# A change to a kernel

A Trainium2 kernel in raw Bass. Each change is traced through the code before it is run; then its result is given, and at the end why.

## The inputs

From the reference program:

~~~python
kernel_name = 'mk_flamingo_gated_d2_seqx_r8_7586e9'
~~~

The reference program's inputs, by name, type and shape:

~~~text
x: float32 [64, 64, 256]
ctx_512: float32 [64, 64, 64]
g_xattn: float32 [2]
g_ffn: float32 [2]
L0_ffn_gate_w: float32 [1024, 256]
L0_ffn_gate_b: float32 [1024]
L0_ffn_val_w: float32 [1024, 256]
L0_ffn_val_b: float32 [1024]
L0_ffn_out_w: float32 [256, 1024]
L0_ffn_out_b: float32 [256]
L1_xattn_Wq: float32 [2048, 256]
L1_xattn_w_kc_q: float32 [16, 128, 192]
L1_xattn_w_kc_kv: float32 [16, 128, 64]
L1_xattn_W_qr: float32 [16, 192, 64]
L1_xattn_W_kr: float32 [16, 64, 64]
L1_xattn_Wo: float32 [256, 2048]
L1_ffn_gate_w: float32 [8, 256]
L1_ffn_gate_b: float32 [8]
L1_ffn_bias: float32 [8]
L1_ffn_w1: float32 [8, 176, 256]
L1_ffn_b1: float32 [8, 176]
L1_ffn_w2: float32 [8, 256, 176]
L1_ffn_b2: float32 [8, 256]
~~~

## The kernel

This version passes the check below. Parts that the changes do not touch are left out, as marked.

~~~python
from contextlib import ExitStack
import numpy as np
import concourse.bass as bass
from concourse import mybir
ALU = mybir.AluOpType
ACT = mybir.ActivationFunctionType
AX = mybir.AxisListType
F32 = mybir.dt.float32
F16 = mybir.dt.float16
BF16 = mybir.dt.bfloat16
P = 128
BATCH, SEQ, D = 64, 64, 256
# ... lines 13 to 19 left out
EXPERTS, EH = 8, 176
EB = EXPERTS * EH // P
ROUND0 = 1536.0
MAGIC = float(2 ** 23 + 0x6600)
S_Q = 2.0 ** 6
S_X = 2.0 ** 8
# ... lines 26 to 33 left out
S_H = 2.0 ** 6
S_W2 = 2.0 ** 6
BIG = float(1.5 * 2 ** 23)
def tiles_loop(eng, depth, stages):
    def iteration(n, parity, static):
        for lag, stage in stages:
            t = n - lag
            if static and not 0 <= t < TILES:
                continue
            stage(t, (parity - lag) % 2, (not static) or t >= 2)
    first = depth + 2 + depth % 2
    for n in range(first):
        iteration(n, n % 2, True)
    with eng.Fori(first, TILES - 1, 2) as n:
        iteration(n, 0, False)
        iteration(n + 1, 1, False)
    for n in range(TILES, TILES + depth):
        iteration(n, n % 2, True)
def build(nc, d, out, last_phase=4):
    with ExitStack() as ctx:
        def sb(name, shape, dt=F32):
            return ctx.enter_context(nc.sbuf_tensor(name, shape, dt))
        def sem(name):
            return ctx.enter_context(nc.semaphore(name))
        xs = sb("xs", [P, TILES, D])
        ctx2 = sb("ctx2", [P, BATCH, CD])
        khT = sb("khT", [P, BATCH, SEQ], F16)
        klT = sb("klT", [P, BATCH, SEQ], F16)
        gT = sb("gT", [P, 4])
        graw = sb("graw", [P, 4])
        g3s = sb("g3s", [P, 2])
        idf = sb("idf", [P, P])
        id16 = sb("id16", [P, P], F16)
        idb = sb("idb", [P, P], BF16)
        part = sb("part", [P, 2])
        half = sb("half", [P, 1])
        kvmask = sb("kvmask", [P, 8])
        rowhalf = sb("rowhalf", [P, 2])
        lomask = sb("lomask", [P, 2, 8])
        wgv = sb("wgv", [P, 2, 2 * HID], BF16)
        wow = sb("wow", [P, 8, D], BF16)
        gam = sb("gam", [P, 4])
        bgv = sb("bgv", [P, 2, HID], BF16)
        bo = sb("bo", [P, D])
        wA = sb("wA", [P, 2, 2, HEADS1 * CD], F16)
        wB = sb("wB", [P, 2, PAIRS1, D], F16)
        cosT = sb("cosT", [P, 2, SEQ])
        sinT = sb("sinT", [P, 2, SEQ])
        cosN = sb("cosN", [P, 2, CD])
        sinN = sb("sinN", [P, 2, CD])
        sel1 = sb("sel1", [16, PAIRS1, P], BF16)
        selr = sb("selr", [48, PAIRS1, P], F16)
        cnt = sb("cnt", [P, PAIRS1, 16], F16)
        w1T = sb("w1T", [P, 2, 2, EXPERTS * EH], F16)
        w2T = sb("w2T", [P, 2, EB, D], F16)
        b1c = sb("b1c", [P, EB])
        gwT = sb("gwT", [P, 2, EXPERTS])
# ... lines 91 to 97 stand in the diff
        bank = [ctx.enter_context(nc.psum_tensor(f"bank{i}", [P, 512], F32)) for i in range(8)]
        class Arena:
            def __init__(self):
                self.at = 0
            def take(self, shape, dt=F32, rows=P):
                n = int(np.prod(shape))
                words = n if dt == F32 else (n + 1) // 2
                a = arena[0:rows, self.at:self.at + words]
                self.at += words + words % 2
                assert self.at <= ARENA
                if dt != F32:
                    a = a.bitcast(dt)
                names = "abcdef"[:len(shape)]
                if len(shape) > 1:
                    a = a.rearrange(f"p ({' '.join(names)}) -> p {' '.join(names)}",
                                    **dict(zip(names, shape)))
                return a
        class Norm:
            bn, agg, var, rstd, shift, xn = (sem(f"ln_{n}") for n in ("bn", "agg", "var", "rstd", "shift", "xn"))
            def __init__(self, ph, mem, scale):
                self.scale = scale
# ... lines 119 to 123 left out
        def held(eng, s, value):
            eng.wait_ge(s, value)
            eng.sem_inc(passed, 1)
        def stats(v, ln, t, p, used):
            if used:
                v.wait_ge(ln.shift, ln.base + t - 1)
            v.bn_stats(ln.stat[:, p, :], xs[:, t, :]).then_inc(ln.bn, 1)
            held(v, ln.bn, ln.base + t + 1)
            v.bn_aggr(ln.mv[:, p, :], ln.stat[:, p, :]).then_inc(ln.agg, 1)
            v.wait_ge(ln.agg, ln.base + t + 1)
            v.tensor_scalar(ln.ve[:, p, :], ln.mv[:, p, 1:2], EPS, ln.scale ** -2, ALU.add, ALU.mult).then_inc(ln.var, 1)
# ... lines 135 to 141 left out
        def normalise(ln, transposed):
            def f(t, p, used):
                a = nc.scalar
                if used:
                    held(a, transposed, t - 1)
                a.wait_ge(ln.shift, ln.base + t + 1)
                dst, src = ln.out[:, p, :], xs[:, t, :]
                if ln is ln1:
                    dst = dst.rearrange("n (g k i) -> n k g i", k=8, g=4)
                    src = src.rearrange("n (k g i) -> n k g i", k=8, g=4)
                a.activation(dst, src, ACT.Identity, scale=ln.rs[:, p, :], bias=ln.sh[:, p, :]).then_inc(ln.xn, 1)
            return f
        m0 = Arena()
        kTf = m0.take([BATCH, SEQ])
        sel1f = m0.take([PAIRS1, P], rows=16)
        sel3f = m0.take([EB, P], rows=24)
        selrf = m0.take([PAIRS1, P], rows=48)
# ... lines 159 to 162 left out
        dq_in = m0b.take([2, 2, 2, RR], rows=96)
        et_in = m0b.take([2, 2, CD], rows=RR)
        ckv_in = m0b.take([2, 2, CD])
        wo_in = m0b.take([2, 2, D])
        ysb = m0b.take([2, 2, D], rows=96)
        zsb = m0b.take([2, D], rows=RR)
# ... lines 169 to 171 left out
        wabs = m0c.take([3, 1])
        wqb = m0c.take([8 * D], BF16)
        rgam = m0c.take([4])
        ones_sum = m0c.take([P])
        bgf = m0c.take([2, HID])
        bgh = m0c.take([2, HID], BF16)
        m0d = Arena()
# ... lines 179 to 184 stand in the diff
        q_abs, q_sum, q_gam, q_rg, q_r1, q_r2, q_bf, q_tr, q_ev, q_bias = (
            sem(f"q_{n}") for n in ("abs", "sum", "gam", "rg", "r1", "r2", "bf", "tr", "ev", "bias"))
        m_ld = [sem("m_ld0"), sem("m_ld1")]
        m_y, m_ye, m_z, m_ze, m_a, m_ae, m_b, m_be = (
            sem(f"m_{n}") for n in ("y", "ye", "z", "ze", "a", "ae", "b", "be"))
        const_loads = [
            (graw[:, :], d["g"]), (idf[:, :], d["ident"]), (kvmask[:, :], d["kvmask"]), (rowhalf[:, :], d["rowhalf"]),
            (lomask[:, :, :], d["lomask"]), (sel1f, d["sel1"]), (sel3f, d["sel3"]), (selrf, d["selr"]), (cntf, d["cnt"]),
            (cosT[:, :, :], d["cosT"]), (sinT[:, :, :], d["sinT"]),
            (cosN[:, :, :], d["cosN"]), (sinN[:, :, :], d["sinN"]), (before[:, :, :], d["before"]),
# ... lines 195 to 201 stand in the diff
        m1 = Arena()
        ln1 = Norm(0, m1, S_Q)
        qA = m1.take([2, 2, 4, SEQ], F16)
        qB = m1.take([2, 2, 4, SEQ], F16)
        kA = m1.take([2, 2, 8, SEQ], F16)
        kB = m1.take([2, 2, 8, SEQ], F16)
        mx1 = m1.take([2, 2, 16])
# ... lines 209 to 213 left out
        (a_qt, a_qe, a_ql, a_kx, a_kb, a_p1, a_mx, a_mt, a_nm, a_s, a_exp, a_vx, a_pv, a_oe, a_o, a_rec, a_att,
# ... lines 215 to 217 left out
        D1 = 5
# ... lines 219 to 226 left out
        rqT = m2.take([2, P], BF16, rows=6)
# ... lines 228 to 250 left out
        nm3 = m3.take([2, P], BF16, rows=16)
        PTf = m3.take([2, 512])
        PT3 = m3.take([2, 2, 2, 512], F16)
        rs3 = m3.take([2, P], rows=16)
        rr3 = m3.take([2, P], F16, rows=48)
# ... lines 256 to 266 left out
        m4 = Arena()
        ln4 = Norm(3, m4, S_X)
        xT4 = m4.take([2, 2, 2, P], F16)
        sc4 = m4.take([2, 8])
        tm4 = m4.take([2, 8])
        gt = m4.take([2, 8, 8])
        eq = m4.take([2, 8, 8])
        rank = m4.take([2, 8])
        half4 = m4.take([2, 8])
        mid4 = m4.take([2, 1])
        dif4 = m4.take([2, 8])
        th4 = m4.take([2, 8])
        es4 = m4.take([2, 8])
        comb = m4.take([2, 8])
# ... lines 281 to 287 stand in the diff
        xo = m4.take([2, D])
        (e_tr, e_te, e_tl, e_hf, e_hh, e_sc, e_s1, e_rt, e_md, e_th, e_rk, e_cc, e_ct, e_cte, e_h, e_sl, e_cb2, e_hs, e_y, e_x, e_out) = (
             sem(f"e_{n}") for n in (
                 "tr", "te", "tl", "hf", "hh", "sc", "s1", "rt", "md", "th", "rk", "cc", "ct", "cte", "h", "sl", "cb2",
                 "hs", "y", "x", "out"))
        D4 = 5
        CHUNKS4 = [(0, 4), (4, 8), (8, EB)]
        block = ctx.enter_context(nc.Block())
        @block.sync
        def _(sp):
            for dst, src in const_loads:
                sp.dma_start(dst, src).then_inc(ld_const, 16)
            for r in range(2):
                sp.dma_start(kTf[64 * r:64 * r + 64], d["ctxT"]).then_inc(ld_kT, 16)
            for i, name in enumerate(("gw", "vw")):
                sp.dma_start(wraw[:, i, :], d[name].rearrange("(c p) i -> p c i", p=P)).then_inc(ld_w0, 16)
            sp.dma_start(wraw[:, 2, :], d["ow"].rearrange("(c p) i -> p c i", p=P)).then_inc(ld_w0, 16)
            sp.dma_start(xs[:, :, :], d["x"].rearrange("(t p) i -> p t i", p=P)).then_inc(ld_x, 16)
            for r in range(2):
                sp.dma_start(ctx2[64 * r:64 * r + 64], d["ctx"].rearrange("b t i -> t b i")).then_inc(ld_x, 16)
# ... lines 308 to 313 stand in the diff
                    sp.wait_ge(m_ae, i - 1)
                hs2 = bass.ts(i, 2)
                sp.dma_start(wq_in[:, p], d["Wq"][hs2].rearrange("h k i -> k h i")).then_inc(m_ld[p], 16)
                sp.dma_start(cq_in[:, p], d["Cq"][hs2].rearrange("h k q -> k h q")).then_inc(m_ld[p], 16)
                for h in range(2):
                    sp.dma_start(dq_in[:, p, h], d["Dq"][bass.ts(i, 2)][h].rearrange("(c q) r -> q c r", q=96)).then_inc(m_ld[p], 16)
                sp.dma_start(et_in[:, p], d["ET"][hs2].rearrange("h r i -> r h i")).then_inc(m_ld[p], 16)
                sp.dma_start(ckv_in[:, p], d["Ckv"][hs2].rearrange("h k i -> k h i")).then_inc(m_ld[p], 16)
                sp.dma_start(wo_in[:, p], d["WoT"][hs2].rearrange("h k o -> k h o")).then_inc(m_ld[p], 16)
            sp.wait_ge(k_lo, 1)
            sp.wait_ge(consts_done, 1)
            pair_weights(0, 0, False)
            pair_weights(1, 1, False)
            with sp.Fori(2, PAIRS1 - 1, 2) as i:
                pair_weights(i, 0, True)
                pair_weights(i + 1, 1, True)
            if last_phase >= 3:
                sp.wait_ge(f_x, TILES)
                def context(t, p, used):
                    if used:
                        sp.wait_ge(l_k2, t - 1)
                        sp.wait_ge(l_k1, t - 1)
                    for r in range(2):
                        rows = slice(64 * r, 64 * r + 64)
                        src = d["ctxT"][:, bass.ts(t, 2), :]
                        src2 = d["ctxTs"][:, bass.ts(t, 2), :]
                        sp.dma_start(kin[rows, p, 0], src).then_inc(l_kin[p], 16)
                        sp.dma_start(kin[rows, p, 1], src2).then_inc(l_kin[p], 16)
                tiles_loop(sp, 0, [(0, context)])
            ready = {1: a_x, 2: f_x, 3: l_x, 4: e_x}[last_phase]
            src = xs
            if last_phase < 4:
                for t in range(TILES):
                    sp.wait_ge(ready, t + 1)
                    sp.dma_start(out[bass.ts(t, P), :], src[:, t, :]).then_inc(e_out, 16)
            else:
                def store(t, p, used):
                    sp.wait_ge(e_x, t + 1)
                    sp.dma_start(out[bass.ts(t, P), :], xs[:, t, :]).then_inc(e_out, 16)
                tiles_loop(sp, 0, [(0, store)])
            sp.wait_ge(e_out, 16 * TILES)
        @block.gpsimd
        def _(g):
# ... lines 357 to 363 left out
                g.wait_ge(q_bias, 2 + 3 * n)
                g.tensor_copy(bgh, bgf).then_inc(q_bias, 1)
                g.wait_ge(q_bias, 3 + 3 * n)
                g.tensor_scalar(bgh, bgh, part[:, n:n + 1], None, ALU.mult).then_inc(q_bias, 1)
                g.wait_ge(q_bias, 4 + 3 * n)
                g.tensor_tensor(bgf, bgf, bgh, ALU.add).then_inc(q_bias, 1)
            g.wait_ge(q_bias, 8)
# ... lines 371 to 377 stand in the diff
            for p in range(2):
                g.tensor_copy(vx[:, p].rearrange("t n (k i) -> t n k i", k=2)[:, :, :, 8],
                              rowhalf[:, :].unsqueeze(1).broadcast_to([P, 8, 2])).then_inc(a_vz, 1)
            g.wait_ge(a_vz, 4)
            def a_keys(t, p, used):
                if used:
                    g.wait_ge(a_s, 4 * t - 4)
# ... lines 385 to 397 left out
            tiles_loop(g, D1, [(0, lambda t, p, u: rstd(g, ln1, t, p, u)), (3, a_values), (1, a_keys)])
            if last_phase >= 2:
                g.wait_ge(a_x, TILES)
                def f_rparts(t, p, used):
# ... lines 402 to 407 left out
                    g.tensor_tensor(rres[:, p, 0:1], r, rpart[:, p, 0:1], ALU.subtract).then_inc(f_rq, 1)
# ... lines 409 to 411 left out
                    g.tensor_tensor(rres[:, p, 1:2], rres[:, p, 0:1], rpart[:, p, 3:4], ALU.subtract).then_inc(f_rq, 1)
# ... lines 413 to 418 left out
                tiles_loop(g, D2, [(2, f_rparts), (0, lambda t, p, u: rstd(g, ln2, t, p, u)), (4, f_xbias)])
            if last_phase >= 3:
# ... lines 421 to 425 left out
                def l_keys(t, p, used):
# ... lines 427 to 438 left out
                    g.tensor_tensor(kbd[:, p, 1], flat, kbd[:, p, 0], ALU.subtract).then_inc(l_kb, 1)
                def l_values(t, p, used):
# ... lines 441 to 456 left out
                    g.tensor_tensor(vbd[:, p, 1], flat, vbd[:, p, 0], ALU.subtract).then_inc(l_vb, 1)
                tiles_loop(g, D3, [(0, lambda t, p, u: rstd(g, ln3, t, p, u)), (3, l_values), (1, l_keys)])
            if last_phase >= 4:
                tiles_loop(g, D4, [(0, lambda t, p, u: rstd(g, ln4, t, p, u))])
        @block.scalar
        def _(a):
# ... lines 463 to 465 left out
            a.activation(khT[:, :, :], kTf, ACT.Copy, scale=S_K).then_inc(k_hi, 1)
            for j in range(6):
# ... lines 468 to 475 left out
                a.activation(dst, src if j < 4 else src.rearrange("p (c i) -> p c i", c=4), ACT.Copy).then_inc(q_ev, 1)
            def pair_evac(i, p, used):
                for h in range(2):
                    a.wait_ge(m_y, 2 * i + h + 1)
                    a.activation(ysb[:, h, :, :], bank[0][0:96, :].rearrange("q (c i) -> q c i", c=2), ACT.Copy).then_inc(m_ye, 1)
                    a.wait_ge(m_z, 2 * i + h + 1)
                    a.activation(zsb[:, h, :], bank[1][0:RR, 0:D], ACT.Copy).then_inc(m_ze, 1)
                a.wait_ge(m_a, i + 1)
                a.activation(wA[:, 0, :, bass.ts(i, P)], bank[2][:, 0:2 * P].rearrange("p (c n) -> p c n", c=2),
                             ACT.Copy, scale=S_A).then_inc(m_ah, 1)
                a.wait_ge(m_b, i + 1)
# ... lines 487 to 496 stand in the diff
                    held(a, a_s, 4 * t - 4)
                a.activation(qB[64:80, p].rearrange("p b g n -> p b (g n)"),
                             bank[3][0:16, 0:2 * P].unsqueeze(1).broadcast_to([16, 2, 2 * P]),
                             ACT.Copy, scale=-1.0 / (S_Q * S_K)).then_inc(a_nm, 1)
            def a_exps(j):
                def f(t, p, used):
                    if used and j == 0:
                        held(a, a_pv, 4 * t - 4)
                    a.wait_ge(a_s, 4 * t + j + 1)
                    a.activation(PT1[:, p, j], bank[4 + j % 2][:, :], ACT.Exp, scale=8.0 ** -0.5 / (S_Q * S_K)).then_inc(a_exp, 1)
                return f
            def a_oevac(t, p, used):
                a.wait_ge(a_pv, 4 * t + 4)
                if used:
                    held(a, a_o, t - 1)
                a.activation(oT1[:, p].rearrange("p g n -> p (g n)"), bank[6][:, :], ACT.Copy).then_inc(a_oe, 1)
            def a_qevac(t, p, used):
                a.wait_ge(a_qt, t + 1)
                if used:
                    held(a, a_s, 4 * t - 4)
                src = bank[0][0:64, :].rearrange("p (g b n) -> p g b n", g=4, b=2)
# ... lines 518 to 524 stand in the diff
                def f_xevac(t, p, used):
                    a.wait_ge(f_tr, t + 1)
                    if used:
                        held(a, f_vp, 2 * t - 2)
                    a.activation(xqT[:, p], bank[0][:, 0:P].bitcast(F16).rearrange("p (c n) -> p c n", c=2),
                                 ACT.Copy, bias=-ROUND0)
                    a.activation(rqT[:, p], bank[7][0:6, 0:P // 2].bitcast(BF16), ACT.Copy).then_inc(f_xe, 1)
                def f_silu(j):
                    def f(t, p, used):
# ... lines 534 to 536 left out
                        a.activation(sil[:, p, j * 512:(j + 1) * 512], bank[1 + j][:, :], ACT.Silu, scale=sg[:, p, 0:1]).then_inc(f_sil, 1)
                    return f
                def f_hevac(t, p, used):
# ... lines 540 to 542 left out
                    a.activation(hqT[:, p], bank[5][:, :].bitcast(F16).rearrange("p (c n) -> p c n", c=8),
                                 ACT.Copy, bias=-ROUND0).then_inc(f_he, 1)
                tiles_loop(a, D2, [(3, f_silu(0)), (3, f_silu(1)), (4, f_hevac), (1, normalise(ln2, f_tr)), (2, f_xevac)])
            if last_phase >= 3:
                a.wait_ge(f_x, TILES)
                def l_tevac(t, p, used):
# ... lines 549 to 551 left out
                    a.activation(xT3[:, p, 0], bank[0][:, 0:2 * P].rearrange("p (c n) -> p c n", c=2), ACT.Copy).then_inc(l_te, 1)
                def l_qevac(j):
                    def f(t, p, used):
# ... lines 555 to 557 left out
                        a.activation(qa[:, p, 0, 4 * j:4 * j + 4], bank[1][:, :].rearrange("p (c n) -> p c n", c=4),
                                     ACT.Copy, scale=S_L / (S_X * S_A)).then_inc(l_qe, 1)
                    return f
                def l_nmax(t, p, used):
# ... lines 562 to 564 left out
                    a.activation(nm3[:, p], bank[3][0:16, 0:P], ACT.Copy, scale=-1.0, bias=S_P * S_L * S_K).then_inc(l_nm, 1)
                def l_exps(b):
                    def f(t, p, used):
# ... lines 568 to 572 left out
                        a.activation(PTf[:, b], bank[4][:, :], ACT.Exp, scale=1.0 / (S_L * S_K)).then_inc(l_exp, 1)
# ... lines 574 to 576 left out
                        a.activation(PT3[:, p, 0, b], PTf[:, b], ACT.Copy).then_inc(l_ph, 1)
                    return f
                def l_revac(b):
                    def f(t, p, used):
# ... lines 581 to 585 left out
                        a.activation(rb3[:, b], bank[6][:, :], ACT.Copy).then_inc(l_re, 1)
                    return f
                def l_chigh(b):
                    def f(t, p, used):
# ... lines 590 to 592 left out
                        a.activation(cT[:, p, 0, :, 64 * b:64 * b + 64], cf[:, p, b].rearrange("p (k n) -> p k n", k=8),
                                     ACT.Copy).then_inc(l_ch, 1)
                    return f
                tiles_loop(a, D3, [(2, l_qevac(0)), (3, l_nmax), (1, normalise(ln3, l_tr)), (3, l_exps(0)), (4, l_revac(0)), (4, l_revac(1)),
                                   (1, l_tevac), (4, l_chigh(0)), (2, l_qevac(1)), (3, l_exps(1)), (4, l_chigh(1))])
            if last_phase >= 4:
                a.wait_ge(l_x, TILES)
                def e_tevac(t, p, used):
                    a.wait_ge(e_tr, t + 1)
                    if used:
                        held(a, e_h, 3 * t - 3)
                    a.activation(xT4[:, p, 0], bank[0][:, 0:2 * P].rearrange("p (c n) -> p c n", c=2), ACT.Copy).then_inc(e_te, 1)
                def e_tanh(t, p, used):
                    a.wait_ge(e_rk, t + 1)
                    if used:
                        held(a, e_cc, 6 * t - 11)
                    a.activation(th4[:, p], dif4[:, p], ACT.Tanh).then_inc(e_th, 1)
                def e_ctev(t, p, used):
# ... lines 611 to 618 stand in the diff
                        if used and c == 0:
                            held(a, e_hf, 3 * t - 3)
                        a.wait_ge(e_h, 3 * t + c + 1)
                        for j in range(j0, j1):
                            last = a.activation(sh4[:, p, j * P:(j + 1) * P], bank[3 + (p + c) % 2][:, (j - j0) * P:(j - j0 + 1) * P],
# ... lines 624 to 630 stand in the diff
            pe.wait_ge(consts_done, 1)
            pe.wait_ge(q_abs, 3)
            pe.matmul(bank[2][:, 0:3], ones_sum, wabs.rearrange("p a b -> p (a b)"), start=True, stop=True).then_inc(q_sum, 1)
            for j in range(6):
                if j >= 2:
                    pe.wait_ge(q_ev, j - 1)
                dst = bank[j % 2][:, :].bitcast(BF16)
                if j < 4:
                    k, m = j // 2, j % 2
                    pe.wait_ge(q_bf, k + 1)
                    for c in range(8):
                        last = pe.transpose(dst[:, c * P:(c + 1) * P], wqb[:, c * D + m * P:c * D + (m + 1) * P], idb[:, :])
                else:
                    m = j - 4
                    pe.wait_ge(q_bf, 3)
                    for c in range(4):
                        for o in range(2):
                            last = pe.transpose(dst[:, c * D + o * P:c * D + (o + 1) * P],
                                                wqb[:, o * HID + (4 * m + c) * P:o * HID + (4 * m + c + 1) * P], idb[:, :])
# ... lines 650 to 689 left out
            def a_trans(t, p, used):
                held(pe, ln1.xn, ln1.base + t + 1)
# ... lines 692 to 697 left out
                q = ln1.out[:, p, :].rearrange("n (g c) -> n g c", g=4)
                for g in range(4):
                    last = pe.transpose(bank[0][0:64, g * P:(g + 1) * P], q[:, g], idf[:, :])
                last.then_inc(a_qt, 1)
# ... lines 702 to 714 left out
            def a_maxT(t, p, used):
# ... lines 716 to 720 left out
                for gp in range(2):
                    last = pe.transpose(bank[3][0:16, gp * P:(gp + 1) * P], mx1[:, p, gp, :], idf[:, :])
# ... lines 723 to 761 left out
            def a_outT(t, p, used):
# ... lines 763 to 767 left out
                for g in range(4):
                    last = pe.transpose(bank[7][:, g * P:(g + 1) * P], oT1[:, p, g], idf[:, :])
                last.then_inc(a_o, 1)
            tiles_loop(pe, D1, [(2, a_trans), (4, a_weighted(0)), (3, a_maxT), (4, a_weighted(1)), (4, a_weighted(2)),
                                (3, a_scores(0)), (3, a_scores(1)), (4, a_weighted(3)), (3, a_scores(2)), (3, a_scores(3)),
                                (2, a_pass1(0)), (2, a_pass1(1)), (4, a_outT), (2, a_pass1(2)), (2, a_pass1(3))])
            if last_phase >= 2:
                pe.wait_ge(a_x, TILES)
                def f_trans(t, p, used):
# ... lines 777 to 786 left out
                    pe.transpose(bank[7][0:6, 0:P // 2].bitcast(BF16), rpart[:, p, :], idb[:, :]).then_inc(f_tr, 1)
# ... lines 788 to 823 left out
                tiles_loop(pe, D2, [(3, f_prod(0, 0)), (3, f_prod(0, 1)), (4, f_htrans), (3, f_prod(1, 0)), (3, f_prod(1, 1)),
                                    (2, f_trans), (4, f_outp)])
            if last_phase >= 3:
                pe.wait_ge(f_x, TILES)
                def l_trans(t, p, used):
# ... lines 829 to 835 left out
                    for c in range(2):
                        last = pe.transpose(bank[0][:, c * P:(c + 1) * P], ln3.out[:, p, c * P:(c + 1) * P], idf[:, :])
# ... lines 838 to 870 left out
                def l_maxT(t, p, used):
# ... lines 872 to 877 left out
                    pe.transpose(bank[3][0:16, 0:P], mx3[:, p], idf[:, :]).then_inc(l_mt, 1)
# ... lines 879 to 950 left out
                tiles_loop(pe, D3, [(2, l_query(0)), (3, l_maxT), (4, l_sums), (5, l_outp(0)), (3, l_scores(0)), (2, l_pass1(0)),
# ... lines 952 to 954 left out
            if last_phase >= 4:
                pe.wait_ge(l_x, TILES)
                def e_trans(t, p, used):
                    held(pe, ln4.xn, ln4.base + t + 1)
# ... lines 959 to 963 left out
                    for c in range(2):
                        last = pe.transpose(bank[0][:, c * P:(c + 1) * P], ln4.out[:, p, c * P:(c + 1) * P], idf[:, :])
                    last.then_inc(e_tr, 1)
                def e_score(t, p, used):
# ... lines 968 to 972 left out
                        pe.wait_ge(e_s1, t)
                    for n, (xp, wp, c) in enumerate((xp, wp, c) for xp, wp in ((0, 0), (0, 1), (1, 0)) for c in range(2)):
                        last = pe.matmul(bank[1][:, 0:8], xT4[:, p, xp, c, :], gw16[:, wp, c, :], start=(n == 0), stop=(n == 5))
                    last.then_inc(e_sc, 1)
                def e_combT(t, p, used):
                    held(pe, e_cc, 6 * t + 6)
                    if used:
# ... lines 980 to 987 stand in the diff
                        if used:
                            held(pe, e_sl, 3 * t + c - 1)
                        elif 3 * t + c >= 2:
                            pe.wait_ge(e_sl, 3 * t + c - 1)
                        for j in range(j0, j1):
                            for n, (wp, xp, k) in enumerate((wp, xp, k) for wp, xp in ((0, 0), (0, 1), (1, 0)) for k in range(2)):
                                last = pe.matmul(bank[3 + (p + c) % 2][:, (j - j0) * P:(j - j0 + 1) * P], w1T[:, wp, k, j * P:(j + 1) * P],
                                                 xT4[:, p, xp, k, :], start=(n == 0), stop=(n == 5))
                        last.then_inc(e_h, 1)
                    return f
                def e_spread(c):
                    def f(t, p, used):
                        j0, j1 = CHUNKS4[c]
                        if c == 0:
                            held(pe, e_cte, t + 1)
                        if used:
                            held(pe, e_hf, 3 * t + c - 1)
                        elif 3 * t + c >= 2:
                            pe.wait_ge(e_hf, 3 * t + c - 1)
                        for j in range(j0, j1):
                            last = pe.matmul(bank[5 + (p + c) % 2][:, (j - j0) * P:(j - j0 + 1) * P], sel3[:, j, :], cT16[:, p],
                                             start=True, stop=True)
                        last.then_inc(e_cb2, 1)
                    return f
                def e_outp(t, p, used):
                    held(pe, e_hs, t + 1)
                    if used:
                        held(pe, e_x, t)
                    elif t:
# ... lines 1017 to 1025 stand in the diff
            v.memset(klT[64:128, :, :], S_Q * S_K)
            v.memset(ones_sum, 1.0)
            v.wait_ge(ld_const, N_CONST)
            v.tensor_tensor(gb8[:, 0, :], gb8[:, 0, :], gb8[:, 1, :], ALU.add)
            v.tensor_copy(id16[:, :], idf[:, :])
            v.tensor_copy(idb[:, :], idf[:, :])
            v.tensor_scalar(gw16[:, 0], gwT[:, :, :], S_W1, None, ALU.mult).then_inc(g_done, 1)
            v.wait_ge(g_done, 1)
            v.scalar_tensor_tensor(gw16[:, 1], gwT[:, :, :], S_W1, gw16[:, 0], ALU.mult, ALU.subtract).then_inc(g_done, 1)
# ... lines 1035 to 1039 left out
            v.scalar_tensor_tensor(klT[0:64, :, :], kTf[0:64], S_K, khT[0:64, :, :], ALU.mult, ALU.subtract).then_inc(k_lo, 1)
# ... lines 1041 to 1048 left out
            for k in range(3):
                v.tensor_scalar(wraw[:, k], wraw[:, k], rgam[:, k:k + 1], BIG, ALU.mult, ALU.add).then_inc(q_r1, 1)
                v.wait_ge(q_r1, k + 1)
                v.tensor_scalar(wraw[:, k], wraw[:, k], BIG, 1.0, ALU.subtract, ALU.min).then_inc(q_r2, 1)
# ... lines 1053 to 1056 left out
            def pair_evac(i, p, used):
                v.wait_ge(m_ah, i + 1)
                v.scalar_tensor_tensor(wA[:, 1, :, bass.ts(i, P)], bank[2][:, 0:2 * P].rearrange("p (c n) -> p c n", c=2),
                                       S_A, wA[:, 0, :, bass.ts(i, P)], ALU.mult, ALU.subtract).then_inc(m_ae, 1)
                v.wait_ge(m_bh, i + 1)
                v.scalar_tensor_tensor(wB[:, 1, i, :], bank[3][:, 0:D], S_B, wB[:, 0, i, :], ALU.mult, ALU.subtract).then_inc(m_be, 1)
            with v.Fori(0, PAIRS1, 1) as i:
                pair_evac(i, 0, True)
# ... lines 1065 to 1070 stand in the diff
            v.tensor_scalar(bo[:, :], bo[:, :], gT[:, 2:3], None, ALU.mult)
            v.tensor_scalar(g3s[:, 0:1], gT[:, 1:2], 1.0 / (S_C * S_B), None, ALU.mult).then_inc(g_done, 1)
# ... lines 1073 to 1079 stand in the diff
                        held(v, a_mt, t - 1)
                    b, gp = j // 2, j % 2
                    v.wait_ge(a_p1, 4 * t + j + 1)
                    v.tensor_reduce(mx1[:, p, gp, 8 * b:8 * b + 8], bank[1 + j % 2][:, :].rearrange("p (k n) -> p k n", k=8),
                                    AX.X, ALU.max).then_inc(a_mx, 1)
                return f
            def a_qlow(t, p, used):
# ... lines 1087 to 1089 left out
                v.tensor_tensor(qA[64:128, p].rearrange("p b g n -> p g b n"),
                                bank[0][0:64, :].rearrange("p (g b n) -> p g b n", g=4, b=2),
                                qA[0:64, p].rearrange("p b g n -> p g b n"), ALU.subtract).then_inc(a_ql, 1)
# ... lines 1093 to 1103 left out
            tiles_loop(v, D1, [(5, a_final), (2, a_qlow), (0, lambda t, p, u: stats(v, ln1, t, p, u)),
                               (2, a_max(0)), (2, a_max(1)), (2, a_max(2)), (2, a_max(3))])
            if last_phase >= 2:
# ... lines 1107 to 1143 left out
                tiles_loop(v, D2, [(5, f_final), (2, f_quant), (0, lambda t, p, u: stats(v, ln2, t, p, u)), (3, f_hidden)])
            if last_phase >= 3:
# ... lines 1146 to 1158 left out
                def l_tlow(t, p, used):
                    v.wait_ge(l_te, t + 1)
                    v.tensor_tensor(xT3[:, p, 1], bank[0][:, 0:2 * P].rearrange("p (c n) -> p c n", c=2), xT3[:, p, 0],
                                    ALU.subtract).then_inc(l_tl, 1)
                def l_qlow(j):
                    def f(t, p, used):
                        v.wait_ge(l_qe, 2 * t + j + 1)
                        v.scalar_tensor_tensor(qa[:, p, 1, 4 * j:4 * j + 4].rearrange("p k n -> p (k n)"), bank[1][:, :],
                                               S_L / (S_X * S_A), qa[:, p, 0, 4 * j:4 * j + 4].rearrange("p k n -> p (k n)"),
                                               ALU.mult, ALU.subtract).then_inc(l_ql, 1)
                    return f
                def l_plow(b):
                    def f(t, p, used):
                        v.wait_ge(l_ph, 2 * t + b + 1)
                        v.tensor_tensor(PT3[:, p, 1, b], PTf[:, b], PT3[:, p, 0, b], ALU.subtract).then_inc(l_pl, 1)
                    return f
                def l_rsum(t, p, used):
# ... lines 1176 to 1182 left out
                    v.scalar_tensor_tensor(rr3[32:48, p], rs3[:, p], S_R, rr3[0:16, p], ALU.mult, ALU.subtract).then_inc(l_rl, 1)
# ... lines 1184 to 1190 left out
                def l_clow(b):
                    def f(t, p, used):
                        v.wait_ge(l_ch, 2 * t + b + 1)
                        half_b = slice(64 * b, 64 * b + 64)
                        v.tensor_tensor(cT[:, p, 1, :, half_b], cf[:, p, b].rearrange("p (k n) -> p k n", k=8),
                                        cT[:, p, 0, :, half_b], ALU.subtract).then_inc(l_cl, 1)
# ... lines 1197 to 1200 left out
                tiles_loop(v, D3, [(2, l_qlow(0)), (4, l_rsum), (0, lambda t, p, u: stats(v, ln3, t, p, u)),
# ... lines 1202 to 1204 left out
            if last_phase >= 4:
                v.wait_ge(l_x, TILES)
                def e_route(t, p, used):
# ... lines 1208 to 1229 left out
                    v.tensor_scalar(dif4[:, p], sc4[:, p], mid4[:, p], None, ALU.subtract).then_inc(e_rk, 1)
                def e_comb(t, p, used):
                    v.wait_ge(e_th, t + 1)
                    if used:
                        held(v, e_ct, t - 1)
                    v.scalar_tensor_tensor(comb[:, p], th4[:, p], 1.0, half4[:, p], ALU.add, ALU.mult).then_inc(e_cc, 1)
                    v.wait_ge(e_cc, 6 * t + 1)
                    v.tensor_copy(cpart[:, p, 0:8], comb[:, p]).then_inc(e_cc, 1)
                    v.wait_ge(e_cc, 6 * t + 2)
                    v.tensor_tensor(cres[:, p, 0], comb[:, p], cpart[:, p, 0:8], ALU.subtract).then_inc(e_cc, 1)
                    v.wait_ge(e_cc, 6 * t + 3)
                    v.tensor_copy(cpart[:, p, 8:16], cres[:, p, 0]).then_inc(e_cc, 1)
                    v.wait_ge(e_cc, 6 * t + 4)
                    v.tensor_tensor(cres[:, p, 1], cres[:, p, 0], cpart[:, p, 8:16], ALU.subtract).then_inc(e_cc, 1)
                    v.wait_ge(e_cc, 6 * t + 5)
                    v.tensor_copy(cpart[:, p, 16:24], cres[:, p, 1]).then_inc(e_cc, 1)
                def e_tlow(t, p, used):
                    v.wait_ge(e_te, t + 1)
                    v.tensor_tensor(xT4[:, p, 1], bank[0][:, 0:2 * P].rearrange("p (c n) -> p c n", c=2), xT4[:, p, 0],
                                    ALU.subtract).then_inc(e_tl, 1)
                def e_scale(c):
                    def f(t, p, used):
                        j0, j1 = CHUNKS4[c]
                        v.wait_ge(e_sl, 3 * t + c + 1)
                        v.wait_ge(e_cb2, 3 * t + c + 1)
# ... lines 1255 to 1273 stand in the diff
    r = np.arange(P)
    c["part"] = np.zeros((P, 2), np.float32)
    c["part"][:6] = [[0, 0], [-1, 0], [-1, -1], [0, 0], [-1, 0], [0, 0]]
    c["kvmask"] = ((r[:, None] % 64) // 8 == np.arange(8)[None, :]).astype(np.float32)
    c["rowhalf"] = (r[:, None] // 64 == np.arange(2)[None, :]).astype(np.float32)
    lomask = np.zeros((P, 2, 8), np.float32)
    lomask[:64] = c["kvmask"][:64, None, :]
# ... lines 1281 to 1284 left out
    sel1 = np.zeros((16, PAIRS1, P), np.float32)
# ... lines 1286 to 1289 left out
    unit = np.arange(EB * P) // EH
    c["sel3"] = np.tile((unit[None, :] == np.arange(8)[:, None]).astype(np.float32).reshape(8, EB, P), (3, 1, 1))
    c["selr"] = np.concatenate([sel1, np.zeros_like(sel1), sel1])
    cnt = np.zeros((P, PAIRS1, 16), np.float32)
# ... lines 1294 to 1297 left out
    f = np.float32
    inv = (f(1.0) / np.power(f(10000.0), np.arange(0, CD, 2, dtype=f) / f(CD), dtype=f)).astype(f)
    freqs = np.arange(SEQ, dtype=f)[:, None] * inv[None, :]
    sin = np.repeat(np.sin(freqs), 2, axis=-1).astype(f)
    cos = np.repeat(np.cos(freqs), 2, axis=-1).astype(f)
    sign = np.where(np.arange(CD) < CD // 2, -1, 1).astype(f)
    def diagonal(a):
        return (S_K * np.kron(np.eye(2, dtype=f), a)).reshape(P, 2, 64).astype(f)
    c["cosN"], c["sinN"] = diagonal(cos), diagonal(sin * sign)
    c["cosT"], c["sinT"] = diagonal(cos.T), diagonal((sin * sign).T)
    c["before"] = np.broadcast_to((np.arange(8)[None, :] < np.arange(8)[:, None]).astype(np.float32), (P, 8, 8))
    return c
def kernel(x, ctx_512, g_xattn, g_ffn, L0_ffn_gate_w, L0_ffn_gate_b, L0_ffn_val_w, L0_ffn_val_b, L0_ffn_out_w,
           L0_ffn_out_b, L1_xattn_Wq, L1_xattn_w_kc_q, L1_xattn_w_kc_kv, L1_xattn_W_qr, L1_xattn_W_kr, L1_xattn_Wo,
           L1_ffn_gate_w, L1_ffn_gate_b, L1_ffn_bias, L1_ffn_w1, L1_ffn_b1, L1_ffn_w2, L1_ffn_b2):
# ... lines 1313 to 1315 left out
    ctx = np.asarray(ctx_512)
    ctxT = ctx.transpose(2, 0, 1)
    arrays.update(
        x=np.asarray(x).reshape(BATCH * SEQ, D),
        ctx=ctx, ctxT=ctxT, ctxTs=np.concatenate([ctxT[32:], ctxT[:32]]),
        g=np.broadcast_to(np.concatenate([np.asarray(g_xattn), np.asarray(g_ffn)])[None, :], (P, 4)),
        gw=np.asarray(L0_ffn_gate_w), vw=np.asarray(L0_ffn_val_w),
        ow=np.asarray(L0_ffn_out_w).reshape(2, P, HID).reshape(2 * P, HID),
        bg=np.asarray(L0_ffn_gate_b)[None, :], bv=np.asarray(L0_ffn_val_b)[None, :], bo=np.asarray(L0_ffn_out_b)[None, :],
        Wq=np.asarray(L1_xattn_Wq).reshape(HEADS1, KD, D), Cq=np.asarray(L1_xattn_w_kc_q),
        Dq=np.asarray(L1_xattn_W_qr), ET=np.asarray(L1_xattn_W_kr).transpose(0, 2, 1),
        Ckv=np.asarray(L1_xattn_w_kc_kv), WoT=np.asarray(L1_xattn_Wo).T.reshape(HEADS1, KD, D),
        gwT=np.asarray(L1_ffn_gate_w).T.reshape(2, P, EXPERTS).transpose(1, 0, 2),
        gb=np.asarray(L1_ffn_gate_b)[None, :], gbias=np.asarray(L1_ffn_bias)[None, :],
# ... lines 1330 to 1336 stand in the diff
    d = {k[3:]: nc.dram_tensor(k, v.shape, mybir.dt.from_np(v.dtype), kind="ExternalInput").ap()
         for k, v in arrays.items()}
    out = nc.dram_tensor("out", (BATCH * SEQ, D), F32, kind="ExternalOutput").ap()
    build(nc, d, out, LAST_PHASE)
    got = run_bass_kernel_spmd(nc, [arrays], core_ids=[0])
    return got.results[0]["out"].reshape(BATCH, SEQ, D)
LAST_PHASE = 4
~~~

## The check

Each version is built for the chip and then run in the instruction-level simulator with its race detector on. The run must end, and the outputs must be finite and agree with the reference within bounds. A version can fail by a data race, a semaphore race, a deadlock, NaN or inf, wrong values, a read of memory that it has not written, or a refusal by the build. The simulator fills memory that was never written with NaN and refuses most reads of bytes that still belong to an earlier tile.

## Change 1, to the kernel above

~~~diff
--- before.py
+++ after.py
@@ -91,7 +91,7 @@
         gw16 = sb("gw16", [P, 2, 2, EXPERTS], F16)
         gb8 = sb("gb8", [P, 2, EXPERTS])
         before = sb("before", [P, 8, 8])
-        b2s = sb("b2s", [EXPERTS, D])
+        b2s = sb("b2s", [3 * EXPERTS, 3, D], BF16)
         sel3 = sb("sel3", [24, EB, P], BF16)
         ARENA = 18 * 1024
         arena = sb("arena", [P, ARENA])
@@ -179,6 +179,7 @@
         m0d.at = m0d_at
         w1f = m0d.take([2, EXPERTS * EH])
         w2f = m0d.take([EB, D])
+        b2f = m0d.take([D], rows=3 * EXPERTS)
         ld_const, ld_x, ld_kT, ld_w0, ld_w1 = (sem(n) for n in ("ld_const", "ld_x", "ld_kT", "ld_w0", "ld_w1"))
         consts_done, tanh_done, g_done = sem("consts_done"), sem("tanh_done"), sem("g_done")
         k_hi, k_lo, w_hi, w_lo, m_ah, m_bh = (sem(n) for n in ("k_hi", "k_lo", "w_hi", "w_lo", "m_ah", "m_bh"))
@@ -195,7 +196,7 @@
             (bo[:, :], d["bo"].broadcast_to([P, D])), (bgf[:, 0, :], d["bg"].broadcast_to([P, HID])),
             (bgf[:, 1, :], d["bv"].broadcast_to([P, HID])), (part[:, :], d["part"]),
             (gb8[:, 0, :], d["gb"].broadcast_to([P, EXPERTS])), (gb8[:, 1, :], d["gbias"].broadcast_to([P, EXPERTS])),
-            (b1c[:, :], d["b1"]), (b2s[:, :], d["b2"]), (gwT[:, :, :], d["gwT"]),
+            (b1c[:, :], d["b1"]), (gwT[:, :, :], d["gwT"]),
         ]
         N_CONST = 16 * len(const_loads)
         N_X = 16 * 3
@@ -281,7 +282,6 @@
         cpart = m4.take([2, 24], BF16)
         cres = m4.take([2, 2, 8])
         cT16 = m4.take([2, P], BF16, rows=24)
-        cTf = m4.take([2, P], F32, rows=8)
         hs = m4.take([2, 2, EB * P], F16)
         hf = m4.take([2, EB * P])
         sh4 = m4.take([2, EB * P])
@@ -308,6 +308,7 @@
             sp.wait_ge(q_ev, 6)
             sp.dma_start(w1f, d["w1T"]).then_inc(ld_w1, 16)
             sp.dma_start(w2f, d["w2T"]).then_inc(ld_w1, 16)
+            sp.dma_start(b2f, d["b2"]).then_inc(ld_w1, 16)
             def pair_weights(i, p, used):
                 if used:
                     sp.wait_ge(m_be, i - 1)
@@ -371,7 +372,7 @@
             g.tensor_copy(bgv[:, :, :], bgf).then_inc(q_bias, 1)
             g.wait_ge(m_be, PAIRS1)
             g.wait_ge(m_ae, PAIRS1)
-            g.wait_ge(w_lo, 2)
+            g.wait_ge(w_lo, 7)
             for p in range(2):
                 g.memset(vx[:, p], 0.0).then_inc(a_vz, 1)
             g.wait_ge(a_vz, 2)
@@ -487,10 +488,10 @@
                 a.activation(wB[:, 0, i, :], bank[3][:, 0:D], ACT.Copy, scale=S_B).then_inc(m_bh, 1)
             with a.Fori(0, PAIRS1, 1) as i:
                 pair_evac(i, 0, True)
-            a.wait_ge(ld_w1, 32)
+            a.wait_ge(ld_w1, 48)
             a.activation(w1T[:, 0], w1f, ACT.Copy, scale=S_W1).then_inc(w_hi, 1)
             a.activation(w2T[:, 0], w2f, ACT.Copy, scale=S_W2).then_inc(w_hi, 1)
-            a.wait_ge(w_lo, 2)
+            a.wait_ge(w_lo, 7)
             def a_nmax(t, p, used):
                 a.wait_ge(a_mt, t + 1)
                 if used:
@@ -518,7 +519,7 @@
                 a.activation(qA[0:64, p].rearrange("p b g n -> p g b n"), src, ACT.Copy).then_inc(a_qe, 1)
                 a.wait_ge(a_qe, 2 * t + 1)
                 a.activation(qB[0:64, p], qA[0:64, p], ACT.Copy).then_inc(a_qe, 1)
-            tiles_loop(a, D1, [(2, a_qevac), (3, a_nmax), (3, a_exps(0)), (3, a_exps(1)), (4, a_oevac), (1, normalise(ln1, a_qt)),
+            tiles_loop(a, D1, [(3, a_nmax), (2, a_qevac), (3, a_exps(0)), (3, a_exps(1)), (4, a_oevac), (1, normalise(ln1, a_qt)),
                                (3, a_exps(2)), (3, a_exps(3))])
             if last_phase >= 2:
                 a.wait_ge(a_x, TILES)
@@ -611,8 +612,7 @@
                     a.wait_ge(e_ct, t + 1)
                     if used:
                         held(a, e_y, t - 1)
-                    a.activation(cT16[:, p], bank[2][0:24, 0:P // 2].bitcast(BF16), ACT.Copy)
-                    a.activation(cTf[:, p], bank[2][0:8, P:2 * P], ACT.Copy, scale=S_H * S_W2).then_inc(e_cte, 1)
+                    a.activation(cT16[:, p], bank[2][0:24, 0:P // 2].bitcast(BF16), ACT.Copy).then_inc(e_cte, 1)
                 def e_silu(c):
                     def f(t, p, used):
                         j0, j1 = CHUNKS4[c]
@@ -624,7 +624,13 @@
                                                 ACT.Silu, bias=b1c[:, j:j + 1], scale=1.0 / (S_X * S_W1))
                         last.then_inc(e_sl, 1)
                     return f
-                tiles_loop(a, D4, [(2, e_tevac), (3, e_silu(0)), (1, normalise(ln4, e_tr)), (3, e_ctev), (3, e_silu(1)), (3, e_silu(2)), (2, e_tanh)])
+                def e_high(t, p, used):
+                    a.wait_ge(e_hf, 3 * t + 3)
+                    if used:
+                        held(a, e_y, t - 1)
+                    a.activation(hs[:, p, 0], hf[:, p], ACT.Copy).then_inc(e_hh, 1)
+                tiles_loop(a, D4, [(2, e_tevac), (3, e_silu(0)), (3, e_ctev), (3, e_silu(1)), (1, normalise(ln4, e_tr)),
+                                   (3, e_silu(2)), (2, e_tanh), (3, e_high)])
         @block.tensor
         def _(pe):
             pe.wait_ge(ld_const, N_CONST)
@@ -980,8 +986,7 @@
                         held(pe, e_cte, t)
                     elif t:
                         pe.wait_ge(e_cte, t)
-                    pe.transpose(bank[2][0:24, 0:P // 2].bitcast(BF16), cpart[:, p], idb[:, :])
-                    pe.transpose(bank[2][0:8, P:2 * P], comb[:, p], idf[:, :]).then_inc(e_ct, 1)
+                    pe.transpose(bank[2][0:24, 0:P // 2].bitcast(BF16), cpart[:, p], idb[:, :]).then_inc(e_ct, 1)
                 def e_hid(c):
                     def f(t, p, used):
                         j0, j1 = CHUNKS4[c]
@@ -1017,9 +1022,11 @@
                         pe.wait_ge(e_x, t)
                     for n, (j, hp, wp) in enumerate((j, hp, wp) for j in range(EB) for hp, wp in ((0, 0), (0, 1), (1, 0))):
                         pe.matmul(bank[7][:, 0:D], hs[:, p, hp, j * P:(j + 1) * P], w2T[:, wp, j, :], start=(n == 0), stop=False)
-                    pe.matmul(bank[7][:, 0:D], cTf[:, p], b2s[:, :], start=False, stop=True).then_inc(e_y, 1)
-                tiles_loop(pe, D4, [(2, e_trans), (3, e_hid(0)), (3, e_hid(1)), (3, e_combT), (3, e_spread(0)), (3, e_spread(1)), (2, e_score),
-                                    (3, e_hid(2)), (3, e_spread(2)), (4, e_outp)])
+                    for n in range(3):
+                        last = pe.matmul(bank[7][:, 0:D], cT16[:, p], b2s[:, n, :], start=False, stop=(n == 2))
+                    last.then_inc(e_y, 1)
+                tiles_loop(pe, D4, [(2, e_trans), (3, e_hid(0)), (3, e_combT), (3, e_hid(1)), (3, e_spread(0)), (3, e_spread(1)),
+                                    (2, e_score), (3, e_hid(2)), (3, e_spread(2)), (4, e_outp)])
         @block.vector
         def _(v):
             v.memset(half[:, :], -0.5)
@@ -1065,6 +1072,15 @@
             v.wait_ge(w_hi, 2)
             v.scalar_tensor_tensor(w1T[:, 1], w1f, S_W1, w1T[:, 0], ALU.mult, ALU.subtract).then_inc(w_lo, 1)
             v.scalar_tensor_tensor(w2T[:, 1], w2f, S_W2, w2T[:, 0], ALU.mult, ALU.subtract).then_inc(w_lo, 1)
+            v.wait_ge(ld_w1, 48)
+            for n in range(3):
+                if n:
+                    v.wait_ge(w_lo, 1 + 2 * n)
+                v.tensor_scalar(b2s[:, n, :], b2f, S_H * S_W2 if n == 0 else 1.0, None, ALU.mult).then_inc(w_lo, 1)
+                if n < 2:
+                    v.wait_ge(w_lo, 3 + 2 * n)
+                    v.scalar_tensor_tensor(b2f, b2f, S_H * S_W2 if n == 0 else 1.0, b2s[:, n, :],
+                                           ALU.mult, ALU.subtract).then_inc(w_lo, 1)
             v.wait_ge(ld_x, N_X)
             v.wait_ge(tanh_done, 1)
             v.tensor_scalar(gam[:, 3:4], gam[:, 2:3], gT[:, 2:3], None, ALU.mult)
@@ -1073,7 +1089,7 @@
             v.tensor_scalar(g3s[:, 1:2], gT[:, 3:4], 1.0 / (S_H * S_W2), None, ALU.mult).then_inc(g_done, 1)
             v.wait_ge(m_ae, PAIRS1)
             v.wait_ge(m_be, PAIRS1)
-            v.wait_ge(w_lo, 2)
+            v.wait_ge(w_lo, 7)
             def a_max(j):
                 def f(t, p, used):
                     if used and j == 0:
@@ -1255,19 +1271,16 @@
                         v.scalar_tensor_tensor(hf[:, p, j0 * P:j1 * P], sh4[:, p, j0 * P:j1 * P], S_H, bank[5 + (p + c) % 2][:, 0:(j1 - j0) * P],
                                                ALU.mult, ALU.mult).then_inc(e_hf, 1)
                     return f
-                def e_split(t, p, used):
-                    v.wait_ge(e_hf, 3 * t + 3)
+                def e_low(t, p, used):
+                    v.wait_ge(e_hh, t + 1)
                     if used:
                         held(v, e_y, t - 1)
-                    v.tensor_copy(hs[:, p, 0], hf[:, p]).then_inc(e_hh, 1)
-                    v.wait_ge(e_hh, t + 1)
                     v.tensor_tensor(hs[:, p, 1], hf[:, p], hs[:, p, 0], ALU.subtract).then_inc(e_hs, 1)
                 def e_final(t, p, used):
                     v.wait_ge(e_y, t + 1)
                     v.scalar_tensor_tensor(xs[:, t, :], bank[7][:, 0:D], g3s[:, 1:2], xs[:, t, :], ALU.mult, ALU.add).then_inc(e_x, 1)
-                tiles_loop(v, D4, [(5, e_final), (3, e_comb), (0, lambda t, p, u: stats(v, ln4, t, p, u)),
-                                   (2, e_tlow), (3, e_scale(0)), (3, e_scale(1)),
-                                   (2, e_route), (3, e_scale(2)), (3, e_split)])
+                tiles_loop(v, D4, [(5, e_final), (3, e_comb), (4, e_low), (0, lambda t, p, u: stats(v, ln4, t, p, u)),
+                                   (2, e_tlow), (3, e_scale(0)), (3, e_scale(1)), (2, e_route), (3, e_scale(2))])
 def constants():
     c = {}
     c["ident"] = np.eye(P, dtype=np.float32)
@@ -1330,7 +1343,7 @@
         w1T=np.asarray(L1_ffn_w1).reshape(EXPERTS * EH, D).T.reshape(2, P, EXPERTS * EH).transpose(1, 0, 2),
         b1=np.asarray(L1_ffn_b1).reshape(EB, P).T,
         w2T=np.asarray(L1_ffn_w2).transpose(0, 2, 1).reshape(EB, P, D).transpose(1, 0, 2),
-        b2=np.asarray(L1_ffn_b2),
+        b2=np.tile(np.asarray(L1_ffn_b2), (3, 1)),
     )
     arrays = {f"in_{k}": np.ascontiguousarray(v) for k, v in arrays.items()}
     nc = bacc.Bacc("TRN2", target_bir_lowering=False, num_devices=1)
~~~

### Trace

1. Hunks in order.
- b2s becomes `[24, 3, D]` BF16.
- `b2f` is taken from m0d, 24 rows, 256 words.
- The b2 load leaves const_loads; `N_CONST` is computed from the length.
- `cTf` goes from m4.
- Sync gains a third ld_w1 DMA into b2f.
- GpSimd, ScalarE and VectorE waits on w_lo rise from 2 to 7; ScalarE's ld_w1 wait rises from 32 to 48.
- Phase 1 ScalarE order: a_nmax goes before a_qevac.
- e_ctev and e_combT lose their F32 halves in bank 2.
- ScalarE gains e_high (hs half 0) and its phase 4 list is reordered.
- e_outp ends with three matmuls of cT16 against b2s into bank 7; PE's e_combT moves before e_hid(1).
- VectorE gains a loop splitting b2f into b2s, incrementing w_lo.
- e_split becomes e_low at lag 4.
- Host b2 is tiled three times, to (24, 256).

2. Shapes and values of the bias term. cpart holds three BF16 parts of comb in columns 0:8, 8:16 and 16:24, so cT16 is `[24, P]`. The host tiles b2 to 24 rows. For each n, `cT16[:, p]` times `b2s[:, n, :]` contracts 24 rows and gives (sum of comb parts) times part n of b2. The factor S_H * S_W2 moves from cTf into b2s at n == 0, and the remainder carries it on. It matches hf at S_H and w2T at S_W2, undone by `1.0 / (S_H * S_W2)`. Both operands are BF16 in SBUF, and the output is 256 fp32 in one bank. The arithmetic agrees with the old product.

3. Loads. ld_w1 receives 16 from each of three DMAs, total 48. ScalarE and VectorE both wait for 48, the full total, so no partial count can pass. `N_CONST = 16 * len(const_loads)` follows the removed entry. The start of m0d (`m0d_at`) is left out, so its total cannot be formed; growth is 256 words.

4. How does w_lo count through the new split? Before it, `w1T[:, 1]` gives 1 and `w2T[:, 1]` gives 2. That the total was 2 is shown by the old waits `wait_ge(w_lo, 2)`.
- n = 0: no first wait. `tensor_scalar(b2s[:, 0, :], b2f, ...)` brings w_lo to 3. `v.wait_ge(w_lo, 3 + 2 * n)` is 3, which is right. `scalar_tensor_tensor(b2f, b2f, ..., b2s[:, 0, :])` brings it to 4.
- n = 1: `v.wait_ge(w_lo, 1 + 2 * n)` is 3. The write of b2f just issued is the fourth increment. Value 3 was already reached before that write was issued, so this wait passes at once. `tensor_scalar(b2s[:, 1, :], b2f, ...)` then reads b2f with nothing holding it behind the write. It gives 5; the inner wait is 5, right; the second b2f write gives 6.
- n = 2: the wait is 1 + 4 = 5, already met, while the b2f write is number 6. The read of b2f for `b2s[:, 2, :]` is again unheld. It gives 7.
The final 7 matches the waits elsewhere, so nothing hangs; only the two waits on the b2f write are one short.

5. Could engine order alone cover that read? The two instructions are neighbours on VectorE: one writes all 256 columns of b2f, the next reads them. The Trainium skill's Vector engine page says the drain after every DVE op does not make a same-engine read after write safe: the tail columns of a tile the previous op wrote were read stale, and a semaphore or an intervening op each remove that. The only thing between is the wait with the already met value, which the sequencer handles alone. Other code in this kernel puts a true wait in such places, for example `v.wait_ge(q_r1, k + 1)` between the two writes of `wraw[:, k]`. The two b2f accesses are therefore unordered, on every schedule.

6. Does e_low at lag 4 protect hf and hs? At trip n, ScalarE's e_high(n-3) waits for e_hf at 3t + 3, all three chunks, then reads hf and writes hs half 0. VectorE's e_low(n-4) waits `e_hh, t + 1`, so it sees that half complete. hf slot p is rewritten by e_scale(t+2) at trip t+5, after e_low(t) at trip t+4, which has waited for e_high(t). hs is rewritten only after `held(..., e_y, t - 1)`, which is tile t-2's last matmul. PE waits `e_hs, t + 1`, which implies e_hh. These are ordered.

7. cT16 now lives until e_outp. e_ctev(t) for a reused slot holds on `e_y, t - 1`, and e_y is incremented by the last cT16 matmul of tile t-2. e_spread(0) waits e_cte before e_outp of that tile on the same PE. The slot is safe. comb is no longer read by PE, and cpart stays guarded by e_ct.

8. Do the new orders deadlock? Take phase 4, trip n.
- PE: trans(n-2) uses xn from trip n-1; combT(n-3) needs e_comb(n-3), early in VectorE's trip, fed by tanh of trip n-1.
- ScalarE: ctev(n-3) follows silu0 and needs only combT. spread0 then runs, then score(n-2), fed by tevac and tlow.
- VectorE: route follows scale1, which needs silu1 and spread1, both earlier than score and tanh. scale2 needs silu2 and spread2; silu2 sits before tanh, so no loop forms. e_high waits for scale2, after route.
- VectorE's e_low(n-4) needs e_high of trip n-1, and final(n-5) needs outp of trip n-1.
In phase 1, a_nmax(n-3) needs PE's a_maxT(n-3), placed after a_trans(n-2) and a_weighted(0)(n-4). Those rest on normalise and exponentials of trip n-1; the inner waits of a_trans and a_maxT are left out. No cycle appears in the printed lines.

9. Weighing. The cross-engine changes close. The fault met first, in setup, is the read of b2f at n = 1 under a wait of 3 where the write is increment 4; n = 2 repeats it with 5 against 6. The two b2f accesses are unordered, so the race detector's report is the likely failure. The forecast is a data race on b2f.

Verdict before the run: it fails with a data race (chance of passing: 6 in 100).

### Result

The version failed with a data race.

~~~text
RaceCondition: Single-core race (core 0)
READ(arena) without proper synchronization with prior op WRITE(arena) which is DVE instruction #47, but this READ is only synchronized with DVE instructions through #46.
Prior Instruction I-8416 : DVE TensorScalarPtr wait:S[w_lo]>=3 out=[dt.float32@arena_set+13312:[[18432, 24], [1, 256]]] in=[dt.float32@arena_set+13312:[[18432, 24], [1, 256]], 4096, dt.bfloat16@b2s_set:[[768, 24], [1, 256]]] op0=AluOpType.mult reverse0=False op1=AluOpType.subtract reverse1=False apply_transpose=False is_tensor_scalar_addr=False is_scalar_tensor_tensor=True is_tensor_tensor_scan=False negate_second_output=False  update:S[w_lo]++1
Current Instruction I-8418 : DVE TensorScalarPtr wait:S[w_lo]>=3 out=[dt.bfloat16@b2s_set+256:[[768, 24], [1, 256]]] in=[dt.float32@arena_set+13312:[[18432, 24], [1, 256]], 1] op0=AluOpType.mult reverse0=False op1=AluOpType.bypass reverse1=False apply_transpose=False is_tensor_scalar_addr=False is_scalar_tensor_tensor=False is_tensor_tensor_scan=False negate_second_output=False  update:S[w_lo]++1
~~~

## Trying a fix

Step 4 found this fault. I-8416 is the b2f write at n = 0, increment 4 of `w_lo`; I-8418 is the read for `b2s[:, 1, :]`, waiting only for 3. The outer wait must count each b2f write: 4, then 6, hence `2 + 2 * n`.

~~~diff
--- before.py
+++ after.py
@@ -1076,5 +1076,5 @@
             for n in range(3):
                 if n:
-                    v.wait_ge(w_lo, 1 + 2 * n)
+                    v.wait_ge(w_lo, 2 + 2 * n)
                 v.tensor_scalar(b2s[:, n, :], b2f, S_H * S_W2 if n == 0 else 1.0, None, ALU.mult).then_inc(w_lo, 1)
                 if n < 2:
~~~

The outer waits become 4 and 6, each reached by the preceding b2f write; the inner waits stay 3 and 5, and the last increment is still 7. Every awaited value is issued earlier on VectorE, so no deadlock is added. No arena space changes. The remaining risk is a fault in the reordered phases 1 and 4 that this early race hid, where some waits are left out; the printed orders appear closed, so a pass is likely. Chance of passing: 86 in 100.

The patched version passed the check.

The pass confirms that counts 4 and 6 order both rereads of `b2f`, and that no second fault showed in the reordered phases in the simulator; the patched version was not run on a chip. The patch cures the fault, gives up no part of the change, and adds only the order the rereads need. The inner waits of 3 and 5 need no mending. The reordered hunks were not tested alone.

## Why change 1 failed

The rule that decides the case is that program order and the drain after every DVE op do not by themselves let a VectorE instruction read what the VectorE instruction just before it wrote; a wait that counts that write does. It comes from the Trainium skill's Vector engine page and agrees with the message. Before the change, `b2s` came straight from a DMA in `const_loads`, behind `N_CONST`, so no VectorE instruction rewrote its source.

That page reports stale data measured on trn2 when the second op copies only the tail of the tile just written; here the second op reads all 256 columns, and whether a chip returns stale values for these operands is not run.

The trace in hindsight. Step 4 decided it, with the counts 4 against 3 and 6 against 5; step 5 gave the rule. Its sentence "The two b2f accesses are therefore unordered, on every schedule" agrees with the message. Step 3 left the space total open because `m0d_at` is left out; the message places `b2f` at 13312, so its 256 words end at 13568, inside `ARENA`. Step 8 rested partly on the left-out inner waits of a_trans and a_maxT; the pass of the patched version bears it out for the simulator, and agrees with the conclusions of steps 6 and 7. One clause of step 8 is too strong: ctev(n-3) does not need only combT, since for a reused slot it also holds on `e_y`, as step 7 says. That count comes from outp(n-5) in trip n-1, so no loop forms and the conclusion stands.

To carry over. When a change adds a loop in which one engine repeatedly rewrites and rereads a buffer under a shared counting semaphore, number each increment by hand and check that every wait is for at least the count of the write it must follow, not the one before, and that this count can be reached before the wait.
